# A change to a kernel

A Trainium2 kernel in raw Bass. Each change is traced through the code before it is run; then its result is given, and at the end why.

## The inputs

From the reference program:

~~~python
kernel_name = 'mk_xattn_seq_d1_seqx_r2_4d67ff'
_drawn_inputs = setup_inputs
def setup_inputs(seed: int=0):
    np.random.seed(seed)
    _w = jnp.asarray
    def _rec_inputs():
        import jax
        import jax.numpy as jnp
        _rk = jax.random.key(seed)
        x = -0.0002928 + 1 * jax.random.normal(jax.random.fold_in(_rk, 1), (8, 224, 512), jnp.float32)
        _lenS = 224 - jax.random.randint(jax.random.fold_in(_rk, 7), (8,), 0, max(1, 224 // 4) + 1, jnp.int32)
        _lenS2 = 750 - jax.random.randint(jax.random.fold_in(_rk, 8), (8,), 0, max(1, 750 // 4) + 1, jnp.int32)
        _ctx_1024P = jax.random.normal(jax.random.fold_in(_rk, 11), (8, 16, 512), jnp.float32)
        _ctx_1024c = jax.random.dirichlet(jax.random.fold_in(_rk, 511), 0.3 * jnp.ones((16,), jnp.float32), (8, 750))
        _ctx_1024t = jnp.einsum('bsk,bkd->bsd', _ctx_1024c, _ctx_1024P)
        _ctx_1024t = _ctx_1024t * jax.lax.rsqrt(jnp.mean(jnp.square(_ctx_1024t)) + 1e-12) * 0.953939
        ctx_1024 = -1.39393e-06 + 0.999914 * (_ctx_1024t + 0.3 * jax.random.normal(jax.random.fold_in(_rk, 611), (8, 750, 512), jnp.float32))
        return (x, ctx_1024)
    x, ctx_1024 = _rec_inputs()
    def _L0_xattn_setup():
        import jax, jax.numpy as jnp
        import numpy as np
        D_MODEL = 512
        HEADS = 16
        D_K = D_MODEL // HEADS
        key = jax.random.key(seed)
        ks = jax.random.split(key, 12)
        B, S = (2, 1024)
        s = 1.0 / np.sqrt(D_MODEL)
        return {'queries': jax.random.normal(ks[0], (B, S, D_MODEL), jnp.float32), 'keys': jax.random.normal(ks[1], (B, S, D_MODEL), jnp.float32), 'values': jax.random.normal(ks[2], (B, S, D_MODEL), jnp.float32), 'Wq': jax.random.normal(ks[3], (D_MODEL, D_MODEL), jnp.float32) * s, 'bq': jnp.zeros((D_MODEL,), jnp.float32), 'Wk': jax.random.normal(ks[4], (D_MODEL, D_MODEL), jnp.float32) * s, 'bk': jnp.zeros((D_MODEL,), jnp.float32), 'Wv': jax.random.normal(ks[5], (D_MODEL, D_MODEL), jnp.float32) * s, 'bv': jnp.zeros((D_MODEL,), jnp.float32), 'Wo': jax.random.normal(ks[6], (D_MODEL, D_MODEL), jnp.float32) * s, 'bo': jnp.zeros((D_MODEL,), jnp.float32), 'gamma': jnp.ones((D_MODEL,), jnp.float32), 'beta': jnp.zeros((D_MODEL,), jnp.float32)}
    _L0_xattn_all = _L0_xattn_setup()
    _L0_xattn_in = {k: v for k, v in _L0_xattn_all.items() if k in ('Wq', 'bq', 'Wk', 'bk', 'Wv', 'bv', 'Wo', 'bo', 'gamma', 'beta')}
    del _L0_xattn_all
    return {'x': x, 'ctx_1024': ctx_1024, 'L0_xattn_Wq': _L0_xattn_in['Wq'], 'L0_xattn_bq': _L0_xattn_in['bq'], 'L0_xattn_Wk': _L0_xattn_in['Wk'], 'L0_xattn_bk': _L0_xattn_in['bk'], 'L0_xattn_Wv': _L0_xattn_in['Wv'], 'L0_xattn_bv': _L0_xattn_in['bv'], 'L0_xattn_Wo': _L0_xattn_in['Wo'], 'L0_xattn_bo': _L0_xattn_in['bo'], 'L0_xattn_gamma': _L0_xattn_in['gamma'], 'L0_xattn_beta': _L0_xattn_in['beta']}
def setup_inputs(seed=0):
    import zlib
    import numpy as np
    out = dict(_drawn_inputs(seed))
    spreads = {'L0_xattn_bq': (0.0, 0.422),
     'L0_xattn_bk': (0.0, 0.8),
     'L0_xattn_bv': (0.0, 0.1),
     'L0_xattn_bo': (0.0, 0.1),
     'L0_xattn_gamma': (1.0, 0.2),
     'L0_xattn_beta': (0.0, 0.1)}
    factors = {}
    for name, (base, spread) in spreads.items():
        noise = np.random.default_rng([zlib.crc32(name.encode()), seed]).standard_normal(out[name].shape)
        drawn = base * np.exp(spread * noise) if base else spread * noise
        out[name] = jnp.asarray(drawn.astype(out[name].dtype))
    for name, factor in factors.items():
        out[name] = (out[name] * factor).astype(out[name].dtype)
    return out
~~~

## The kernel

This version passes the check below. Parts that the changes do not touch are left out, as marked.

~~~python
from contextlib import ExitStack
import concourse.bass as bass
from concourse import mybir
F32 = mybir.dt.float32
F16 = mybir.dt.float16
ALU = mybir.AluOpType
ACT = mybir.ActivationFunctionType
AX = mybir.AxisListType
WSCALE = 16.0
DMA = 16
def build(nc, x, ctx_tokens, Wq, bq, Wk, bk, Wv, bv, Wo, bo, gamma, beta, out):
    B, NQ, D = x.shape
    NK = ctx_tokens.shape[1]
    HEADS = 16
    DK = D // HEADS
    P = 128
    DT = D // P
    QP = NQ // 2
    KT = 6
    KP = NK // KT
    KH = NK // 2
    HG = P // DK
    UNITS = HEADS // HG
    UNIT = 2 * HG
    STEPS = UNIT * UNITS
    LAST = B - 1
# ... lines 27 to 33 stand in the diff
    assert QP * 2 == NQ and KP * KT == NK and UNITS % 2 == 0 and STACK_ROWS + HG <= P and KT == 6
    OWN = {0: ("K", 2, 0), 1: ("V", 0), 2: ("K", 2, 1), 3: ("V", 1), 4: ("Q", 2), 5: ("V", 2), 6: ("K", 3, 0),
           7: ("V", 3), 8: ("K", 3, 1), 9: ("V", 4), 10: ("Q", 3), 11: ("V", 5)}
    NEXT = {13: ("ctxT", 0), 14: ("ctxT", 1), 15: ("ctxT", 2), 16: ("K", 0, 0), 17: ("K", 1, 0), 18: ("ctxT", 3),
# ... lines 38 to 54 stand in the diff
        found.update(NEXT if not known or b < LAST else {})
        found.update(OUTPUT if not known or b > 0 else {})
        return found
    def has_next(b):
        return NEXT.items() <= tasks_of(b).items()
    def has_output(b):
        return OUTPUT.items() <= tasks_of(b).items()
    def iteration_tasks(b):
        found, splits = {}, 0
        for place, (s, t) in enumerate(sorted(tasks_of(b).items())):
            found[s] = (t, place, splits)
            splits += t[0] in SPLIT_KINDS
        return found
    def tasks_before(b):
        if isinstance(b, int):
            return PRO + sum(len(tasks_of(i)) for i in range(b))
# ... lines 71 to 76 stand in the diff
        def sb(name, shape, dt=F32):
            return stack.enter_context(nc.sbuf_tensor(name, shape, dt))
        def psum(name, shape):
# ... lines 80 to 89 stand in the diff
        x_in = sb("x_in", [P, 2, D])
        ctxT = sb("ctxT", [P, 2, DT, NK], F16)
        xT = sb("xT", [P, 2, DT, NQ], F16)
        KQ = NK + NQ
        Kc, Qc = slice(0, NK), slice(NK, KQ)
        parts = sb("parts", [P, UNITS, 2, KQ], F16)
        stacks = sb("stacks", [STACK_ROWS + HG, UNITS, HG, KQ], F16)
        v_next = sb("v_next", [P, KT, D])
        v_now = sb("v_now", [P, KT, D])
# ... lines 99 to 104 stand in the diff
        ones = sb("ones", [P, DK])
        recip = sb("recip", [P, NQ])
        attn = sb("attn", [P, NQ])
        attn_parts = sb("attn_parts", [P, 2, UNITS, NQ], F16)
        resid = sb("resid", [P, 2, D])
        y = sb("y", [P, 2, D])
        stats = sb("stats", [P, 2, 6])
        mean_var = sb("mean_var", [P, 2, 2])
        var_eps = sb("var_eps", [P, 2])
        rstd = sb("rstd", [P, 2])
        eps = sb("eps", [P, 1])
        minus_half = sb("minus_half", [P, 1])
        bias = {w: sb(f"b{w}_in", [P, DT]) for w in "qkv"}
        bias16 = {w: sb(f"b{w}16", [P, DT]) for w in "qkv"}
        rows = {n: sb(f"{n}_row", [P, D]) for n in ("gamma", "beta", "bo")}
        ident = sb("ident", [P, P])
        ctx_loaded, x_loaded = sem("ctx_loaded"), sem("x_loaded")
# ... lines 122 to 135 stand in the diff
        pick_zero, pick_ready = sem("pick_zero"), sem("pick_ready")
        pair_sums_ready, two_sums_ready, head_sums_ready = sem("pair_sums_ready"), sem("two_sums_ready"), sem("head_sums_ready")
        const_ready, resid_ready, var_eps_ready, rstd_ready = sem("const_ready"), sem("resid_ready"), sem("var_eps_ready"), sem("rstd_ready")
        y_scaled, y_ready = sem("y_scaled"), sem("y_ready")
        def need(eng, s, value):
            if not isinstance(value, int) or value > 0:
                eng.wait_ge(s, value)
        def dram(t, b):
            return t[b] if isinstance(b, int) else t[bass.ds(b, 1)].rearrange("a t d -> (a t) d")
        def batches(eng, iteration):
            iteration(0)
            with eng.Fori(1, LAST - 1) as b:
                iteration(b)
            iteration(LAST - 1)
            iteration(LAST)
            iteration(B)
        def unit_before(b, g, back):
            u = UNITS * b + g - back
            return u if not isinstance(u, int) or 0 <= u < NU else None
        def has_step(b, s):
            return not isinstance(b, int) or 0 <= STEPS * b + s < STEPS * B
        def pieces_of(s):
            i = s % UNIT
            return (2 * i - 4, 2 * i - 3) if i >= 2 else ()
        def split_views(t, bank, part):
            kind = t[0]
            if kind == "ctxT":
                i = t[1]
                return ctxT[:, part, :, KP * i:KP * i + KP], bank[:, 0:DT * KP].rearrange("p (k t) -> p k t", k=DT), None
            if kind == "xT":
                i = t[1]
                return xT[:, part, :, QP * i:QP * i + QP], bank[:, 0:DT * QP].rearrange("p (k t) -> p k t", k=DT), None
            if kind == "W":
                return wT[t[1]][:, part, t[2], :], bank[:, :], None
            g = t[1]
            if kind == "K":
                return parts[:, g, part, KH * t[2]:KH * t[2] + KH], bank[:, 0:KH], bias16["k"][:, g:g + 1]
            return parts[:, g, 1 - part, Qc], bank[:, 0:NQ], bias16["q"][:, g:g + 1]
        block = stack.enter_context(nc.Block())
        @block.sync
        def _(sp):
            def load_ctx(b):
                sp.dma_start(ctx_in[0:KP], dram(ctx_tokens, b).rearrange("(k p) d -> p k d", p=KP)).then_inc(ctx_loaded, DMA)
            def load_x(b):
                sp.dma_start(x_in[0:QP], dram(x, b).rearrange("(q p) d -> p q d", p=QP)).then_inc(x_loaded, DMA)
            def load_resid(b):
                sp.dma_start(resid[0:QP], dram(x, b).rearrange("(q p) d -> p q d", p=QP)).then_inc(resid_loaded, DMA)
            def fill_stack(g):
                for h in range(HG):
                    rows_of_h = slice(DK * h, DK * h + DK)
# ... lines 186 to 212 stand in the diff
            load_resid(0)
            def iteration(b):
                tasks = iteration_tasks(b)
                before = tasks_before(b)
                def after(*kinds):
                    return before + max(tasks[STEP_OF[t]][1] for t in kinds) + 1
                if 0 in tasks:
                    for g in (2, 3):
                        sp.wait_ge(task_saved, after(("K", g, 0), ("K", g, 1), ("Q", g)))
                        fill_stack(g)
                    for k in range(KT):
                        if has_output(b):
                            sp.wait_ge(attn_ready, KT * (UNITS * b - 1) + k + 1)
                        if isinstance(b, int):
                            sp.wait_ge(task_saved, after(("V", k)))
                        move_v(k)
                if has_next(b):
                    if not (isinstance(b, int) and b == LAST - 1):
                        sp.wait_ge(task_ready, after(*[("ctxT", i) for i in range(KT)]))
                        load_ctx(b + 2)
                        sp.wait_ge(task_ready, after(("xT", 0), ("xT", 1)))
                        load_x(b + 2)
                    sp.wait_ge(task_saved, after(("K", 0, 0), ("K", 0, 1), ("Q", 0)))
                    fill_stack(0)
                if has_output(b):
                    for q in range(2):
                        sp.wait_ge(y_ready, 2 * (b - 1) + q + 1)
                        store(b - 1, q)
                    if has_step(b, 0):
                        sp.wait_ge(stored, 2 * DMA * b)
                        load_resid(b)
                if has_next(b):
                    sp.wait_ge(task_saved, after(("K", 1, 0), ("K", 1, 1), ("Q", 1)))
                    fill_stack(1)
            batches(sp, iteration)
            sp.wait_ge(stored, DMA * 2 * B)
        @block.tensor
        def _(pe):
            def task(t, n, bank, batch):
                kind = t[0]
                if kind == "ctxT":
                    pe.wait_ge(ctx_loaded, DMA * (batch + 1))
                    for k in range(DT):
                        last = nc.tensor.transpose(bank[:, KP * k:KP * k + KP], ctx_in[0:KP, t[1], P * k:P * k + P], ident[0:KP, 0:KP])
                elif kind == "xT":
                    pe.wait_ge(x_loaded, DMA * (batch + 1))
                    for k in range(DT):
                        last = nc.tensor.transpose(bank[:, QP * k:QP * k + QP], x_in[0:QP, t[1], P * k:P * k + P], ident[0:QP, 0:QP])
                elif kind == "W":
                    pe.wait_ge(w_loaded[t[1]], DMA)
                    for f in range(DT):
                        last = nc.tensor.transpose(bank[:, P * f:P * f + P], w_in[:, "qkvo".index(t[1]), f, P * t[2]:P * t[2] + P], ident[:])
                else:
                    first, n_mm = True, 3 * DT
                    for k in range(DT):
                        for a, c in ((0, 0), (0, 1), (1, 0)):
                            if kind == "K":
                                g, half = t[1], t[2]
                                dst, lhsT, rhs = bank[:, 0:KH], wT["k"][:, a, k, P * g:P * g + P], ctxT[:, c, k, KH * half:KH * half + KH]
                            elif kind == "Q":
                                g = t[1]
                                dst, lhsT, rhs = bank[:, 0:NQ], wT["q"][:, a, k, P * g:P * g + P], xT[:, c, k, :]
                            elif kind == "V":
                                i = t[1]
                                dst, lhsT, rhs = bank[0:KP, :], ctxT[:, a, k, KP * i:KP * i + KP], wT["v"][:, c, k, :]
                            else:
                                q = t[1]
                                dst, lhsT, rhs = bank[0:QP, :], attn_parts[:, a, k, QP * q:QP * q + QP], wT["o"][:, c, k, :]
                            n_mm -= 1
                            last = nc.tensor.matmul(dst, lhsT, rhs, start=first, stop=(n_mm == 0))
                            first = False
# ... lines 284 to 298 stand in the diff
                                            top[0:QP, g % 2, q, :], ident[0:QP, 0:QP], start=True, stop=True,
                                            tile_position=(0, STACK_ROWS))
                last.then_inc(maxima_turned, 1)
            def scores_keymajor(u, g, piece):
                h, j = piece // 3, piece % 3
                if piece == 0:
                    pe.wait_ge(maxima_saved, u + 1)
                elif piece == 1:
                    need(pe, probs_ready, PIECES * u)
                else:
                    pe.wait_ge(probs_ready, PIECES * u + piece - 1)
                for i in range(2):
                    k = 2 * j + i
                    last = nc.tensor.matmul(ps_scoresT[0:KP, piece % 2, NQ * i:NQ * i + NQ],
                                            stacks[:, g, h, KP * k:KP * k + KP], stacks[:, g, h, Qc],
                                            start=True, stop=True)
                last.then_inc(scoresT_ready, 1)
            def attend(u, g, k, batch):
                if k == 0:
                    pe.wait_ge(probs_ready, PIECES * (u + 1))
                    need(pe, attn_scaled, u)
                if g == 0:
                    pe.wait_ge(v_moved[k], DMA * (batch + 1))
                for h in range(HG):
                    c = DK * h
                    last = nc.tensor.matmul(ps_attn[c:c + DK, 0:NQ], v_now[0:KP, k, P * g + c:P * g + c + DK],
                                            probsT[0:KP, g % 2, h, k, :], start=(k == 0), stop=(k == KT - 1),
                                            tile_position=(0, c))
                last.then_inc(attn_ready, 1)
            def sum_keys(u, g):
                pe.wait_ge(head_sums_ready, HG * (u + 1))
                for h in range(HG):
                    c = DK * h
                    last = nc.tensor.matmul(ps_attn[c:c + DK, SUMS:SUMS + NQ], ones[0:KP, :], head_sums[0:KP, g % 2, h, :],
                                            start=True, stop=True, tile_position=(0, c))
                last.then_inc(sums_ready, 1)
            pe.wait_ge(ident_ready, 1)
            for n, t in enumerate(prologue):
                if n >= PRO_BANKS:
                    pe.wait_ge(task_saved, n - PRO_BANKS + 1)
                if t[0] == "K" and t[1:] == (0, 0):
# ... lines 340 to 346 stand in the diff
            scores(0, 0)
            def iteration(b):
                tasks = iteration_tasks(b)
                before = tasks_before(b)
                for s in range(STEPS):
# ... lines 352 to 358 stand in the diff
                        if s % UNIT == 0:
                            turn_maxima(u, (g - 1) % UNITS)
                        for piece in pieces_of(s):
                            scores_keymajor(u, (g - 1) % UNITS, piece)
                    u = unit_before(b, g, 2)
                    if u is not None:
                        if s % UNIT >= 2:
                            attend(u, (g - 2) % UNITS, s % UNIT - 2, b if g >= 2 else b - 1)
                        if s % UNIT == UNIT - 1:
# ... lines 368 to 389 stand in the diff
                    nc.scalar.activation(dst, src, ACT.Identity, bias=b16).then_inc(high_saved, 1)
                else:
                    nc.scalar.activation(dst, src, ACT.Copy, scale=WSCALE if t[0] == "W" else 1.0).then_inc(high_saved, 1)
            def save_maxima(u, g):
                act.wait_ge(maxima_turned, u + 1)
                nc.scalar.activation(stacks[STACK_ROWS:STACK_ROWS + HG, g, :, Qc],
                                     ps_scoresT[STACK_ROWS:STACK_ROWS + HG, 0:1, 0:NQ].broadcast_to([HG, HG, NQ]),
                                     ACT.Copy, scale=1.0 / MAX_SCALE).then_inc(maxima_saved, 1)
            def exp(u, g, piece):
                h, j = piece // 3, piece % 3
                act.wait_ge(scoresT_ready, PIECES * u + piece + 1)
                if piece == 0:
                    need(act, attn_ready, KT * (u - 1))
                    need(act, pair_sums_ready, HG * (u - 1))
                nc.scalar.activation(probsT[0:KP, g % 2, h, 2 * j:2 * j + 2, :].rearrange("p k q -> p (k q)"),
                                     ps_scoresT[0:KP, piece % 2, 0:2 * NQ], ACT.Exp, scale=SCORE_SCALE).then_inc(probs_ready, 1)
            def attn_high(u, g, task_n):
                act.wait_ge(attn_scaled, u + 1)
                if task_n is not None:
# ... lines 409 to 417 stand in the diff
                for s in range(STEPS):
# ... lines 419 to 425 stand in the diff
                            save_maxima(u, (g - 1) % UNITS)
                        for piece in pieces_of(s):
                            exp(u, (g - 1) % UNITS, piece)
                    u = unit_before(b, g, 3)
                    if u is not None and s % UNIT == 2:
                        after_o = before + tasks[O_STEPS[1]][1] + 1 if g == 3 and has_output(b) else None
                        attn_high(u, (g - 3) % UNITS, after_o)
            batches(act, iteration)
        @block.vector
        def _(dve):
            def save_task(t, n, splits, bank, batch):
                kind = t[0]
# ... lines 438 to 445 stand in the diff
                    elif b16 is not None:
# ... lines 447 to 453 stand in the diff
                        dve.wait_ge(resid_ready, 2 * (batch + 1))
                    nc.vector.scalar_tensor_tensor(y[0:QP, q], bank[0:QP, :], 1.0 / (WSCALE * WSCALE), resid[0:QP, q],
                                                   ALU.mult, ALU.add).then_inc(task_saved, 1)
                    dve.wait_ge(task_saved, n + 1)
                    nc.vector.bn_stats(stats[0:QP, q], y[0:QP, q]).then_inc(stats_ready, 1)
            def mean_of(q):
                nc.vector.bn_aggr(mean_var[0:QP, q], stats[0:QP, q]).then_inc(mean_ready, 1)
            def center(q, batch):
# ... lines 462 to 474 stand in the diff
                nc.vector.reciprocal(recip[:, cols], ps_attn[:, SUMS + QP * half:SUMS + QP * half + QP]).then_inc(recip_ready, 1)
            def scale_attn(u):
                need(dve, attn_high_saved, u)
                need(dve, attn_low_saved, u)
                dve.wait_ge(recip_ready, 2 * (u + 1))
                nc.vector.tensor_tensor(attn[:], ps_attn[:, 0:NQ], recip[:], ALU.mult).then_inc(attn_scaled, 1)
            def attn_low(u, g):
# ... lines 482 to 496 stand in the diff
                for s in range(STEPS):
                    T = STEPS * b + s
# ... lines 499 to 509 stand in the diff
                    if u is not None:
                        if s % UNIT < 2:
                            invert_sums(u, s % UNIT)
                        if s % UNIT == 1:
                            scale_attn(u)
                        if s % UNIT == 3:
                            attn_low(u, (g - 3) % UNITS)
                    if has_output(b) and s - 3 in O_STEPS:
                        center(O_STEPS.index(s - 3), b - 1)
            batches(dve, iteration)
        @block.gpsimd
        def _(pool):
            nc.gpsimd.memset(ident[:], 0.0).then_inc(ident_zero, 1)
            pool.wait_ge(ident_zero, 1)
            nc.gpsimd.affine_select(out=ident[:], in_=ident[:], compare_op=ALU.not_equal, fill=1.0, base=0,
                                    pattern=[[-1, P]], channel_multiplier=1).then_inc(ident_ready, 1)
            nc.gpsimd.memset(ones[:], 1.0).then_inc(ones_ready, 1)
            nc.gpsimd.memset(eps[:], 1e-5).then_inc(const_ready, 1)
            nc.gpsimd.memset(minus_half[:], -0.5).then_inc(const_ready, 1)
            pool.wait_ge(const_ready, 2)
            nc.gpsimd.memset(stacks[STACK_ROWS:STACK_ROWS + HG, :, :, Kc], 0.0).then_inc(pick_zero, 1)
            pool.wait_ge(pick_zero, 1)
            for g in range(UNITS):
                k_rows = stacks[STACK_ROWS:STACK_ROWS + HG, g, :, Kc]
                last = nc.gpsimd.affine_select(out=k_rows, in_=k_rows, compare_op=ALU.not_equal, fill=-MAX_SCALE,
                                               base=0, pattern=[[-1, HG], [0, NK]], channel_multiplier=1)
            last.then_inc(pick_ready, 1)
            pool.wait_ge(pick_ready, 1)
            def sum_head(u, g, h):
                n = HG * u + h
                pool.wait_ge(probs_ready, PIECES * u + 3 * h + 3)
                need(pool, head_sums_ready, n)
                nc.gpsimd.tensor_tensor(pair_sums[0:KP], probsT[0:KP, g % 2, h, 0:3, :], probsT[0:KP, g % 2, h, 3:6, :],
                                        ALU.add).then_inc(pair_sums_ready, 1)
                if h == 0:
                    need(pool, sums_ready, u - 1)
                pool.wait_ge(pair_sums_ready, n + 1)
                nc.gpsimd.tensor_tensor(head_sums[0:KP, g % 2, h, :], pair_sums[0:KP, 0], pair_sums[0:KP, 1],
                                        ALU.add).then_inc(two_sums_ready, 1)
                pool.wait_ge(two_sums_ready, n + 1)
                nc.gpsimd.tensor_tensor(head_sums[0:KP, g % 2, h, :], head_sums[0:KP, g % 2, h, :], pair_sums[0:KP, 2],
                                        ALU.add).then_inc(head_sums_ready, 1)
            def add_bo(q, batch):
                if q == 0:
                    pool.wait_ge(resid_loaded, DMA * (batch + 1))
                nc.gpsimd.tensor_tensor(resid[0:QP, q], resid[0:QP, q], rows["bo"][0:QP], ALU.add).then_inc(resid_ready, 1)
            def rstd_of(q, batch):
                pool.wait_ge(mean_ready, 2 * batch + q + 1)
                nc.gpsimd.tensor_tensor(var_eps[0:QP, q:q + 1], mean_var[0:QP, q, 1:2], eps[0:QP], ALU.add).then_inc(var_eps_ready, 1)
                pool.wait_ge(var_eps_ready, 2 * batch + q + 1)
                nc.gpsimd.tensor_tensor(rstd[0:QP, q:q + 1], var_eps[0:QP, q:q + 1], minus_half[0:QP], ALU.pow).then_inc(rstd_ready, 1)
            def times_gamma(q, batch):
                pool.wait_ge(centered, 2 * batch + q + 1)
                nc.gpsimd.tensor_tensor(y[0:QP, q], y[0:QP, q], rows["gamma"][0:QP], ALU.mult).then_inc(y_scaled, 1)
            def plus_beta(q, batch):
                pool.wait_ge(y_scaled, 2 * batch + q + 1)
                nc.gpsimd.tensor_tensor(y[0:QP, q], y[0:QP, q], rows["beta"][0:QP], ALU.add).then_inc(y_ready, 1)
            pool.wait_ge(rows_loaded, 3 * DMA)
            def iteration(b):
                for s in range(STEPS):
                    g = s // UNIT
                    for back, i, h in ((1, 4, 0), (1, 5, 1), (1, 7, 2), (2, 0, 3)):
                        u = unit_before(b, g, back)
                        if u is not None and s % UNIT == i:
                            sum_head(u, (g - back) % UNITS, h)
                    if has_output(b):
                        for q in range(2):
                            if s == 9 + q:
                                add_bo(q, b - 1)
                            if s == O_STEPS[q] + 1:
                                rstd_of(q, b - 1)
                            if s == O_STEPS[q] + 3:
                                times_gamma(q, b - 1)
                            if s == O_STEPS[q] + 4:
                                plus_beta(q, b - 1)
            batches(pool, iteration)
_INS = ["x", "ctx_1024", "L0_xattn_Wq", "L0_xattn_bq", "L0_xattn_Wk", "L0_xattn_bk", "L0_xattn_Wv", "L0_xattn_bv",
        "L0_xattn_Wo", "L0_xattn_bo", "L0_xattn_gamma", "L0_xattn_beta"]
def kernel(**inputs):
# ... lines 589 to 593 left out
    for name in _INS:
        a = np.ascontiguousarray(inputs[name])
        arrays[f"in_{name}"] = a
        args.append(nc.dram_tensor(f"in_{name}", a.shape, mybir.dt.from_np(a.dtype), kind="ExternalInput").ap())
    result = nc.dram_tensor("out_y", inputs["x"].shape, F32, kind="ExternalOutput").ap()
# ... lines 599 to 601 left out
~~~

## The check

Each version is built for the chip and then run in the instruction-level simulator with its race detector on. The run must end, and the outputs must be finite and agree with the reference within bounds. A version can fail by a data race, a semaphore race, a deadlock, NaN or inf, wrong values, a read of memory that it has not written, or a refusal by the build. The simulator fills memory that was never written with NaN and refuses most reads of bytes that still belong to an earlier tile.

## Change 1, to the kernel above

~~~diff
--- before.py
+++ after.py
@@ -27,7 +27,9 @@
     SCORE_SCALE = 1.0 / (WSCALE * WSCALE * float(DK) ** 0.5)
     SPLIT_ROWS = ((0, 0), (1, 0), (0, 1))
     STACK_ROWS = DK * len(SPLIT_ROWS)
-    STACK_DMAS = 4 * HG
+    STACK_DMAS = 4
+    HALVES = 2 * STEPS
+    RING = 3
     PIECES = 3 * HG
     MAX_SCALE = 1024.0
     NU = B * UNITS
@@ -38,17 +40,17 @@
             19: ("ctxT", 4), 21: ("ctxT", 5), 22: ("xT", 0), 24: ("K", 0, 1), 25: ("xT", 1), 26: ("Q", 0),
             28: ("K", 1, 1), 29: ("Q", 1)}
     OUTPUT = {20: ("O", 0), 23: ("O", 1)}
+    assert all(len(t) % 2 == 0 for t in (OWN, NEXT, OUTPUT))
     assert not OWN.keys() & NEXT.keys() and not (OWN.keys() | NEXT.keys()) & OUTPUT.keys()
     O_STEPS = sorted(OUTPUT)
     STEP_OF = {t: s for s, t in {**OWN, **NEXT, **OUTPUT}.items()}
     SPLIT_KINDS = ("ctxT", "xT", "K", "Q", "W")
-    prologue = ([("ctxT", i) for i in range(KT)] + [("W", "k", k) for k in range(DT)] + [("xT", 0), ("xT", 1)]
-                + [("W", "q", k) for k in range(DT)])
+    prologue = [("xT", 0), ("xT", 1)] + [("ctxT", i) for i in range(KT)] + [("W", w, k) for w in "kq" for k in range(DT)]
     for g in range(2):
         prologue += [("K", g, 0), ("K", g, 1), ("Q", g)]
     prologue += [("W", w, k) for w in "vo" for k in range(DT)]
     PRO = len(prologue)
-    PRO_BANKS = 4
+    PRO_BIASES = prologue.index(("K", 0, 0))
     def tasks_of(b):
         known = isinstance(b, int)
         found = dict(OWN) if not known or b < B else {}
@@ -71,6 +73,10 @@
         return PRO - len(OUTPUT) + (len(OWN) + len(NEXT) + len(OUTPUT)) * b
     def splits_before(b):
         return len([t for t in prologue if t[0] in SPLIT_KINDS]) + len([t for t in {**OWN, **NEXT}.values() if t[0] in SPLIT_KINDS]) * b
+    def inputs_of(t):
+        if t not in NEXT.values() or t[0] not in "KQ":
+            return []
+        return [("xT", 0), ("xT", 1)] if t[0] == "Q" else [("ctxT", i) for i in range(3 * t[2], 3 * t[2] + 3)]
     def batch_of(t, s, b):
         return b - 1 if s in OUTPUT else b + 1 if s in NEXT else b
     with ExitStack() as stack:
@@ -80,10 +86,12 @@
             return stack.enter_context(nc.psum_tensor(name, shape, F32))
         def sem(name):
             return stack.enter_context(nc.semaphore(name))
-        ps_scores = psum("ps_scores", [P, 4, 512])
+        ps_scores = psum("ps_scores", [P, RING, 512])
         ps_scoresT = psum("ps_scoresT", [P, 2, 512])
         ps_attn = psum("ps_attn", [P, 512])
-        ps_task = psum("ps_task", [P, 512])
+        ps_task = psum("ps_task", [P, 2, 512])
+        pro_banks = [ps_scores[:, i] for i in range(RING)] + [ps_task[:, i] for i in range(2)]
+        PRO_BANKS = len(pro_banks)
         SUMS = 256
         wT = {w: sb(f"w{w}T", [P, 2, DT, D], F16) for w in "qkvo"}
         ctx_in = sb("ctx_in", [P, KT, D])
@@ -99,6 +107,7 @@
         probsT = sb("probsT", [P, 2, HG, KT, NQ])
         w_in = probsT[:].rearrange("p u h k q -> p (u h k q)")[:, 0:4 * DT * D].rearrange(
             "p (w t d) -> p w t d", w=4, t=DT)
+        top_halves = sb("top_halves", [P, 2, HG, 2])
         top = sb("top", [P, 2, 2, HG])
         pair_sums = sb("pair_sums", [P, 3, NQ])
         head_sums = sb("head_sums", [P, 2, HG, NQ])
@@ -122,14 +131,14 @@
         w_loaded = {w: sem(f"w{w}_loaded") for w in "qkvo"}
         bias_loaded, rows_loaded = sem("bias_loaded"), sem("rows_loaded")
         resid_loaded = sem("resid_loaded")
-        stacked = [sem(f"stacked{g}") for g in range(UNITS)]
+        stacked = [[sem(f"stacked{g}_{h}") for h in range(HG)] for g in range(UNITS)]
         v_moved = [sem(f"v_moved{k}") for k in range(KT)]
         stored = sem("stored")
         scores_ready, maxima_turned, scoresT_ready = sem("scores_ready"), sem("maxima_turned"), sem("scoresT_ready")
         task_ready, attn_ready, sums_ready = sem("task_ready"), sem("attn_ready"), sem("sums_ready")
         maxima_saved, probs_ready = sem("maxima_saved"), sem("probs_ready")
         high_saved, attn_high_saved = sem("high_saved"), sem("attn_high_saved")
-        top_ready, task_saved = sem("top_ready"), sem("task_saved")
+        half_top_ready, top_ready, task_saved = sem("half_top_ready"), sem("top_ready"), sem("task_saved")
         recip_ready, attn_scaled, attn_low_saved = sem("recip_ready"), sem("attn_scaled"), sem("attn_low_saved")
         stats_ready, mean_ready, centered, bias_ready = sem("stats_ready"), sem("mean_ready"), sem("centered"), sem("bias_ready")
         ones_ready, ident_zero, ident_ready = sem("ones_ready"), sem("ident_zero"), sem("ident_ready")
@@ -186,27 +195,29 @@
                     for r, (q_part, k_part) in enumerate(SPLIT_ROWS):
                         to = slice(DK * r, DK * r + DK)
                         if q_part != k_part:
-                            sp.dma_start(stacks[to, g, h, :], parts[rows_of_h, g, k_part, :]).then_inc(stacked[g], DMA)
+                            sp.dma_start(stacks[to, g, h, :], parts[rows_of_h, g, k_part, :]).then_inc(stacked[g][h], DMA)
                         else:
-                            sp.dma_start(stacks[to, g, h, Kc], parts[rows_of_h, g, k_part, Kc]).then_inc(stacked[g], DMA)
-                            sp.dma_start(stacks[to, g, h, Qc], parts[rows_of_h, g, 1 - q_part, Qc]).then_inc(stacked[g], DMA)
+                            sp.dma_start(stacks[to, g, h, Kc], parts[rows_of_h, g, k_part, Kc]).then_inc(stacked[g][h], DMA)
+                            sp.dma_start(stacks[to, g, h, Qc], parts[rows_of_h, g, 1 - q_part, Qc]).then_inc(stacked[g][h], DMA)
             def move_v(k):
                 sp.dma_start(v_now[0:KP, k], v_next[0:KP, k]).then_inc(v_moved[k], DMA)
             def store(b, q):
                 sp.dma_start(dram(out, b).rearrange("(q p) d -> p q d", p=QP)[:, q], y[0:QP, q]).then_inc(stored, DMA)
+            def load_w(w, W):
+                sp.dma_start(w_in[:, "qkvo".index(w)], W.rearrange("(t p) d -> p t d", p=P)).then_inc(w_loaded[w], DMA)
+            load_x(0)
             load_ctx(0)
-            for i, (w, W) in enumerate((("k", Wk), ("q", Wq), ("v", Wv), ("o", Wo))):
-                sp.dma_start(w_in[:, "qkvo".index(w)], W.rearrange("(t p) d -> p t d", p=P)).then_inc(w_loaded[w], DMA)
-                if i == 0:
-                    load_x(0)
-                    for name, v in (("k", bk), ("q", bq), ("v", bv)):
-                        sp.dma_start(bias[name][:], v.rearrange("(t p) -> p t", p=P), allow_slow_non_contiguous=True).then_inc(bias_loaded, DMA)
+            load_w("k", Wk)
+            for name, v in (("k", bk), ("q", bq), ("v", bv)):
+                sp.dma_start(bias[name][:], v.rearrange("(t p) -> p t", p=P), allow_slow_non_contiguous=True).then_inc(bias_loaded, DMA)
+            load_w("q", Wq)
+            load_w("v", Wv)
+            load_w("o", Wo)
             for name, v in (("gamma", gamma), ("beta", beta), ("bo", bo)):
                 sp.dma_start(rows[name][0:QP], v.partition_broadcast(QP)).then_inc(rows_loaded, DMA)
-            sp.wait_ge(task_ready, KT)
+            sp.wait_ge(task_ready, prologue.index(("ctxT", KT - 1)) + 1)
+            load_x(1)
             load_ctx(1)
-            sp.wait_ge(task_ready, prologue.index(("xT", 1)) + 1)
-            load_x(1)
             for g in range(2):
                 sp.wait_ge(task_saved, prologue.index(("Q", g)) + 1)
                 fill_stack(g)
@@ -284,15 +295,17 @@
                 last.then_inc(task_ready, 1)
             def scores(s, batch):
                 g, h, q = s // UNIT, s % UNIT // 2, s % 2
-                if s % UNIT == 0:
-                    pe.wait_ge(stacked[g], DMA * STACK_DMAS * (batch + 1))
+                if q == 0:
+                    pe.wait_ge(stacked[g][h], DMA * STACK_DMAS * (batch + 1))
                 for c in range(2):
-                    last = nc.tensor.matmul(ps_scores[0:QP, 2 * (s % 2) + c, 0:KH],
-                                            stacks[0:STACK_ROWS, g, h, NK + QP * q:NK + QP * q + QP],
-                                            stacks[0:STACK_ROWS, g, h, KH * c:KH * c + KH], start=True, stop=True)
-                last.then_inc(scores_ready, 1)
+                    i = 2 * s + c
+                    before = i - RING if i >= RING else max(j for j in range(HALVES) if (j - i) % RING == 0) - HALVES
+                    need(pe, half_top_ready, HALVES * batch + before + 1)
+                    nc.tensor.matmul(ps_scores[0:QP, i % RING, 0:KH],
+                                     stacks[0:STACK_ROWS, g, h, NK + QP * q:NK + QP * q + QP],
+                                     stacks[0:STACK_ROWS, g, h, KH * c:KH * c + KH], start=True, stop=True).then_inc(scores_ready, 1)
             def turn_maxima(u, g):
-                pe.wait_ge(top_ready, UNIT * (u + 1))
+                pe.wait_ge(top_ready, u + 1)
                 need(pe, probs_ready, PIECES * u - 1)
                 for q in range(2):
                     last = nc.tensor.matmul(ps_scoresT[STACK_ROWS:STACK_ROWS + HG, 0, QP * q:QP * q + QP],
@@ -340,7 +353,7 @@
                     pe.wait_ge(task_saved, prologue.index(("W", "k", DT - 1)) + 1)
                 if t == ("Q", 0):
                     pe.wait_ge(task_saved, prologue.index(("W", "q", DT - 1)) + 1)
-                task(t, n, ps_scores[:, n % PRO_BANKS], 0)
+                task(t, n, pro_banks[n % PRO_BANKS], 0)
             pe.wait_ge(task_saved, PRO)
             pe.wait_ge(pick_ready, 1)
             pe.wait_ge(ones_ready, 1)
@@ -352,7 +365,6 @@
                     T = STEPS * b + s
                     g = s // UNIT
                     if has_step(b, s + 1):
-                        need(pe, top_ready, T)
                         scores((s + 1) % STEPS, b if s < STEPS - 1 else b + 1)
                     u = unit_before(b, g, 1)
                     if u is not None:
@@ -368,22 +380,16 @@
                             sum_keys(u, (g - 2) % UNITS)
                     if s in tasks:
                         t, place, _ = tasks[s]
-                        pe.wait_ge(task_saved, before + place)
+                        pe.wait_ge(task_saved, before + max([place - 1] + [tasks[STEP_OF[i]][1] + 1 for i in inputs_of(t)]))
                         if t == ("O", 0):
                             pe.wait_ge(attn_low_saved, UNITS * b)
-                        task(t, before + place, ps_task, batch_of(t, s, b))
+                        task(t, before + place, ps_task[:, place % 2], batch_of(t, s, b))
             batches(pe, iteration)
         @block.scalar
         def _(act):
-            def high_part(t, n, bank, batch):
-                if t[0] == "V":
-                    act.wait_ge(task_ready, n + 1)
-                    need(act, v_moved[t[1]], DMA * batch)
-                    nc.scalar.copy(v_next[0:KP, t[1]], bank[0:KP, :]).then_inc(task_saved, 1)
+            def high_part(t, n, bank):
                 if t[0] not in SPLIT_KINDS:
                     return
-                if t[0] in "KQ":
-                    need(act, stacked[t[1]], DMA * STACK_DMAS * batch)
                 act.wait_ge(task_ready, n + 1)
                 dst, src, b16 = split_views(t, bank, 0)
                 if b16 is not None:
@@ -409,9 +415,10 @@
                     act.wait_ge(task_ready, task_n)
                 nc.scalar.activation(attn_parts[:, 0, g, :], attn[:], ACT.Identity,
                                      bias=bias16["v"][:, g:g + 1]).then_inc(attn_high_saved, 1)
-            act.wait_ge(bias_ready, 3)
             for n, t in enumerate(prologue):
-                high_part(t, n, ps_scores[:, n % PRO_BANKS], 0)
+                if n == PRO_BIASES:
+                    act.wait_ge(bias_ready, 3)
+                high_part(t, n, pro_banks[n % PRO_BANKS])
             def iteration(b):
                 tasks = iteration_tasks(b)
                 before = tasks_before(b)
@@ -419,7 +426,7 @@
                     g = s // UNIT
                     if s - 1 in tasks:
                         t, place, _ = tasks[s - 1]
-                        high_part(t, before + place, ps_task, batch_of(t, s - 1, b))
+                        high_part(t, before + place, ps_task[:, place % 2])
                     u = unit_before(b, g, 1)
                     if u is not None:
                         if s % UNIT == 0:
@@ -438,8 +445,6 @@
                 if kind in SPLIT_KINDS:
                     dst, src, b16 = split_views(t, bank, 1)
                     high = split_views(t, bank, 0)[0]
-                    if kind in "KQ":
-                        need(dve, stacked[t[1]], DMA * STACK_DMAS * batch)
                     dve.wait_ge(high_saved, splits + 1)
                     if kind == "W":
                         nc.vector.scalar_tensor_tensor(dst, src, WSCALE, high, ALU.mult, ALU.subtract).then_inc(task_saved, 1)
@@ -447,7 +452,11 @@
                         nc.vector.scalar_tensor_tensor(dst, src, b16, high, ALU.add, ALU.subtract).then_inc(task_saved, 1)
                     else:
                         nc.vector.tensor_tensor(dst, src, high, ALU.subtract).then_inc(task_saved, 1)
-                elif kind == "O":
+                elif kind == "V":
+                    dve.wait_ge(task_ready, n + 1)
+                    need(dve, v_moved[t[1]], DMA * batch)
+                    nc.vector.tensor_copy(v_next[0:KP, t[1]], bank[0:KP, :]).then_inc(task_saved, 1)
+                else:
                     q = t[1]
                     dve.wait_ge(task_ready, n + 1)
                     if q == 0:
@@ -462,13 +471,16 @@
                 dve.wait_ge(rstd_ready, 2 * batch + q + 1)
                 nc.vector.tensor_scalar(y[0:QP, q], y[0:QP, q], mean_var[0:QP, q, 0:1], rstd[0:QP, q:q + 1],
                                         ALU.subtract, ALU.mult).then_inc(centered, 1)
-            def row_max(s, T, unit):
-                g, h, q = s // UNIT, s % UNIT // 2, s % 2
-                dve.wait_ge(scores_ready, T + 1)
-                if s % UNIT == 0:
-                    need(dve, maxima_turned, unit - 1)
-                nc.vector.tensor_reduce(top[0:QP, g % 2, q, h:h + 1], ps_scores[0:QP, 2 * (s % 2):2 * (s % 2) + 2, 0:KH],
-                                        AX.XY, ALU.max).then_inc(top_ready, 1)
+            def row_max(s, T):
+                h, q = s % UNIT // 2, s % 2
+                for c in range(2):
+                    dve.wait_ge(scores_ready, 2 * T + c + 1)
+                    nc.vector.tensor_reduce(top_halves[0:QP, q, h, c:c + 1], ps_scores[0:QP, (2 * s + c) % RING, 0:KH],
+                                            AX.X, ALU.max).then_inc(half_top_ready, 1)
+            def unit_top(g, unit):
+                dve.wait_ge(half_top_ready, 2 * UNIT * (unit + 1))
+                need(dve, maxima_turned, unit - 1)
+                nc.vector.tensor_reduce(top[0:QP, g % 2], top_halves[0:QP], AX.X, ALU.max).then_inc(top_ready, 1)
             def invert_sums(u, half):
                 cols = slice(QP * half, QP * half + QP)
                 dve.wait_ge(sums_ready, u + 1)
@@ -482,15 +494,16 @@
                 dve.wait_ge(attn_high_saved, u + 1)
                 nc.vector.scalar_tensor_tensor(attn_parts[:, 1, g, :], attn[:], bias16["v"][:, g:g + 1],
                                                attn_parts[:, 0, g, :], ALU.add, ALU.subtract).then_inc(attn_low_saved, 1)
-            dve.wait_ge(bias_loaded, 3 * DMA)
-            for w in "qkv":
-                nc.vector.tensor_scalar(bias16[w][:], bias[w][:], WSCALE, None, ALU.mult).then_inc(bias_ready, 1)
-            dve.wait_ge(bias_ready, 3)
             splits = 0
             for n, t in enumerate(prologue):
-                save_task(t, n, splits, ps_scores[:, n % PRO_BANKS], 0)
+                if n == PRO_BIASES:
+                    dve.wait_ge(bias_loaded, 3 * DMA)
+                    for w in "qkv":
+                        nc.vector.tensor_scalar(bias16[w][:], bias[w][:], WSCALE, None, ALU.mult).then_inc(bias_ready, 1)
+                    dve.wait_ge(bias_ready, 3)
+                save_task(t, n, splits, pro_banks[n % PRO_BANKS], 0)
                 splits += t[0] in SPLIT_KINDS
-            row_max(0, 0, 0)
+            row_max(0, 0)
             def iteration(b):
                 tasks = iteration_tasks(b)
                 before = tasks_before(b)
@@ -499,11 +512,13 @@
                     g = s // UNIT
                     if s - 1 in tasks:
                         t, place, splits = tasks[s - 1]
-                        save_task(t, before + place, splits_before(b) + splits, ps_task, batch_of(t, s - 1, b))
+                        save_task(t, before + place, splits_before(b) + splits, ps_task[:, place % 2], batch_of(t, s - 1, b))
                     if has_output(b) and s - 1 in O_STEPS:
                         dve.wait_ge(stats_ready, 2 * (b - 1) + O_STEPS.index(s - 1) + 1)
+                    if s % UNIT == UNIT - 1 and has_step(b, s):
+                        unit_top(g, UNITS * b + g)
                     if has_step(b, s + 1):
-                        row_max((s + 1) % STEPS, T + 1, UNITS * b + (s + 1) // UNIT)
+                        row_max((s + 1) % STEPS, T + 1)
                     if has_output(b) and s - 1 in O_STEPS:
                         mean_of(O_STEPS.index(s - 1))
                     u = unit_before(b, g, 3)
~~~

### Trace

1. Hunks, in order.
- Constants: `STACK_DMAS = 4`, `HALVES = 64`, `RING = 3` (HG=4, UNIT=8, STEPS=32, UNITS=4, KT=6, KP=125, KH=375).
- Even-count assert; prologue reordered with xT first; `PRO_BIASES`.
- `inputs_of` lists inputs of NEXT K/Q tasks.
- PSUM: `ps_scores` 4 to 3 banks, `ps_task` 1 to 2; `pro_banks` has five.
- SBUF: `top_halves`, 64 bytes a partition.
- Semaphores: `stacked` per (g, h); `half_top_ready` new.
- SP: fill increments, load order.
- PE: `scores` per half; `turn_maxima` on `u + 1`; task waits loosened to two banks.
- ACT: V copy and the `stacked` wait removed; bias wait moved.
- DVE: `stacked` wait removed, V copy added, `row_max` per half, `unit_top` new, bias work moved.

2. `STACK_DMAS`: SPLIT_ROWS has one equal pair, giving two DMAs, and two unequal pairs, giving one each. That is 4 per (g, h), 64 per batch, matching `DMA * STACK_DMAS * (batch + 1)`. `if q == 0` runs for every h. Key-major reads of all four heads come a unit later on PE, after all four waits. A later fill waits for `task_saved` of tasks PE issued after those waits, so its increments cannot satisfy an older wait.

3. PSUM: 3 + 2 + 1 + 2 = 8 banks, exactly the eight of a partition.

4. Ring. Half i=3 waits for count 1, half 4 for 2. Middle: half 40 (bank 1) waits for 38, so half 37 (bank 1) was reduced. Wrap: 63 is bank 0, 62 bank 2, 61 bank 1. Next batch i=0 gets `before` = 63-64 = -1, waiting for 64b, which includes half 63; i=1 gets -3, waiting for 64b-2, including 61; i=2 gets -2, including 62. DVE uses the same `(2 * s + c) % RING` and waits for `2 * T + c + 1`, the count PE posts after that half. For batch 0 the skipped waits are covered by `pe.wait_ge(task_saved, PRO)`.

5. Can the ring deadlock? PE issues scores(s+1) at step s and needs at most half 2s, reduced in DVE iteration s-1; the wrap needs half 63, reduced in DVE iteration 30, while PE asks at 31. DVE work before those reductions depends on tasks PE issued by step s-2 and on `maxima_turned` of two units back. No cycle appears.

6. `unit_top` at s=7 of a unit: `row_max` for that step was issued at s=6, so 16 halves per unit exist and `2 * UNIT * (unit + 1)` = 16 is exact; it also supplies the same-engine RAW wait. The output `top[0:QP, g % 2]` is [112,2,4], and [112,2,4,2] reduced over X matches in (q, h). `maxima_turned, unit - 1` covers unit-2, the earlier user of that `top` slot. PE asks for `u + 1` one step later, at s%8=0. `has_step(b, s)` keeps it out of iteration B.

7. Does the next unit's `row_max` overwrite `top_halves` while `unit_top` reads it? Right after `unit_top` at s=7, `row_max(8)` writes element q=0,h=0,c=0. Its only wait is `scores_ready`, which does not depend on `top_ready`. Both instructions are on VectorE, whose queue the Trainium skill (PSUM page) gives as strict FIFO; its vector page puts the same-engine danger in a read after a write, where the reader sees stale data. Here the order is read first, then write, and the later instruction streams 375 scores before its single result. The RAW direction is closed in step 6, and WAW across units by the same wait. This remains the thinnest access, but an in-order stream orders it.

8. Removed `stacked` waits before writing `parts`: is a fill DMA still reading? K(0,0) of batch b+1 is task step 16; PE has by then passed `stacked[0][0..3]` for batch b in scores steps 0..7. ACT waits for that task's `task_ready`, DVE for `high_saved`. For g=1, scores 8..15 precede step 17; for g=2, scores 16..23 precede step 0 of the next iteration; for g=3, scores 24..31 precede step 6. Ordered through PE.

9. Task banks: PE waits for `before + place - 1`, so task n-2, the previous user of the bank, is saved. OWN has 12 entries, NEXT 14, OUTPUT 2, so parity holds over iterations. Place 0 waits for `before - 1`, which includes task before-2, bank 0. `task_saved` now has a single incrementing engine, VectorE, in order.

10. With a looser wait, do inputs still arrive? K(0,0) at 16 adds ctxT 0..2 (columns 0..374); K half 1 adds ctxT 3..5; Q adds both xT tasks. OWN tasks start after NEXT: V0 at place 1 waits for `before`, and place 0's K(2,0) waits for `before - 1`, leaving only Q1 uncertain, which it does not read. O(0) retains `attn_low_saved`.

11. `move_v` in the dynamic loop has no `task_saved` wait: only `attn_ready`, posted by attend k at step 10+k. V4 (step 9, place 9): V5's task at step 11 waits for `before + 10`, which includes place 9, before step 14. V5 (place 11): the step 14 task at place 13 waits for `before + 12`, including place 11, before attend 5 at step 15. V0..V3 are earlier still. The chain DVE, PE, SP holds with one step to spare.

12. V copy on DVE: fp32 PSUM to fp32 SBUF, legal; it waits for `task_ready` and for `v_moved` at DMA * batch, so the previous move has finished.

13. Prologue: xT 0-1, ctxT 2-7, Wk 8-11, Wq 12-15, K(0,0) at 16. Reuse after five banks waits for `task_saved` n-4, which includes n-5. The K(0,0) wait on Wk at 12 also covers ctxT and xT. At n=16 ACT waits for `bias_ready` 3; DVE posts these after saving 0..15, which need only ACT's earlier work. SP's wait at 8 means xT and ctxT were transposed, so reloading x_in and ctx_in is safe. Each W load still has its own semaphore.

14. Forecast: no fault found. The riskiest new access is the `top_halves` overwrite after `unit_top`, held by VectorE's queue order; the tightest semaphore chain is `move_v(5)`, closed by the step 14 task's `task_saved` wait. The version should pass.

Verdict before the run: it passes the check (chance of passing: 79 in 100).

### Result

The version failed with a data race.

~~~text
RaceCondition: Single-core race (core 0)
WRITE(top_halves) without proper synchronization with prior op READ(top_halves) which is DVE instruction #57, but this WRITE is only synchronized with DVE instructions through #55.
Prior Instruction I-4855 : DVE TensorReduce wait:S[half_top_ready]>=16 out=[dt.float32@top_set:[[16, 112], [1, 8]]] in=[dt.float32@top_halves_set:[[16, 112], [2, 8], [1, 2]]] op=AluOpType.max axis=AxisListType.X  update:S[top_ready]++1
Current Instruction I-4857 : DVE TensorReduce wait:S[scores_ready]>=17 out=[dt.float32@top_halves_set:[[16, 112], [1, 1]]] in=[dt.float32@ps_scores_set+512:[[1536, 112], [1, 375]]] op=AluOpType.max axis=AxisListType.X  update:S[half_top_ready]++1
~~~

## Trying a fix

The prior READ waits for `half_top_ready` 16, so it is `unit_top` of unit 0. The WRITE waits for `scores_ready` 17 = 2 * 8 + 0 + 1, so it is half 0 of `row_max(8)`, the first of unit 1, writing `top_halves[0:QP, 0, 0, 0:1]`. Both are issued at s = 7, read first. That write is synchronized only through DVE #55, while the read is #57: queue order, on which step 7 relied, does not order completion for this check. The change's single-copy `top_halves` with `unit_top` set this off. A repair can make the overwrite wait for the read's `top_ready`, which counts unit + 1 after it. Waiting right after the reduction covers every unit and the dynamic loop; a second copy of `top_halves` would spend space for the same order.

~~~diff
--- before.py
+++ after.py
@@ -482,4 +482,5 @@
                 need(dve, maxima_turned, unit - 1)
                 nc.vector.tensor_reduce(top[0:QP, g % 2], top_halves[0:QP], AX.X, ALU.max).then_inc(top_ready, 1)
+                dve.wait_ge(top_ready, unit + 1)
             def invert_sums(u, half):
                 cols = slice(QP * half, QP * half + QP)
~~~

`top_ready` rises once per unit, so unit + 1 counts exactly the reduction just issued, and every later `row_max` follows its completion. The instruction depends on nothing behind the wait, so no deadlock cycle is added, and no memory is used. The remaining risk is a second fault hidden behind this early one, in the ring wrap, the two task banks or the removed `stacked` waits; recounting those chains found none. Chance of passing: 86 in 100.

The patched version passed the check.

The pass confirms that ordering the overwrite behind the read removes the race; the patched version was not run on a chip. The wait cures the fault. "for the same order" is false of a second copy: a `g % 2` slot would let the next unit's first `row_max` start unheld and leave the later reuse ordered through PE.

## Why change 1 failed

The rule comes from the message: a VectorE read must be ordered by synchronization before a later VectorE overwrite. Before the change, `row_max` wrote straight into `top` and no VectorE instruction read it back. For a chip the question stays open. The Trainium skill's VectorE page measures a read after a write as stale; here the write follows the read and streams 375 scores first, so harm looks unlikely.

The trace in hindsight. Step 7 asked exactly the right question and closed it wrongly: "an in-order stream orders it". It took the strict FIFO queue as proof that the read had finished, and took a warning about a read after a write as if it cleared the opposite direction.

The printed code showed the expected discipline. `scale_attn` overwrites `attn`, which VectorE itself reads in `attn_low`, and it carries `need(dve, attn_low_saved, u)` for that. Pool does likewise with `need(pool, head_sums_ready, n)` before it rewrites `pair_sums`. In the failing version neither `row_max` nor the end of `unit_top` had such a wait on `top_ready`. Step 14 then named this access the riskiest and still cited queue order as its close.

The ring arithmetic of steps 4 and 5, the bank counts of steps 3 and 9, and the `move_v` chain of step 11 recount correctly.

To carry over. When a change lets one instruction of VectorE or Pool read a buffer and a later one of the same engine overwrite it, look for a semaphore path from the read's completion to the overwrite. Queue order alone does not satisfy this race detector for such a pair.
